# A change to a kernel

A Trainium2 kernel in raw Bass. Each change is traced through the code before it is run; then its result is given, and at the end why.

## The inputs

From the reference program:

~~~python
kernel_name = 'mk_seq_postln_d1_jaxref_r4_7acbf6'
~~~

The reference program's inputs, by name, type and shape:

~~~text
L0_attn_x: float32 [8, 1024, 256]
L0_attn_norm_w: float32 [256]
L0_attn_W_in: float32 [1024, 256]
L0_attn_conv_w: float32 [512, 1, 4]
L0_attn_conv_b: float32 [512]
L0_attn_W_dt: float32 [512, 512]
L0_attn_b_dt: float32 [512]
L0_attn_W_B: float32 [16, 512]
L0_attn_W_C: float32 [16, 512]
L0_attn_A_log: float32 [512, 16]
L0_attn_D_param: float32 [512]
L0_attn_W_out: float32 [256, 512]
L0_attn_residual_scale: float32 []
L0_ffn_w_router: float32 [256, 8]
L0_ffn_w1: float32 [8, 256, 1024]
L0_ffn_b1: float32 [8, 1024]
L0_ffn_w2: float32 [8, 1024, 256]
L0_ffn_b2: float32 [8, 256]
~~~

## The kernel

This version passes the check below. Parts that the changes do not touch are left out, as marked.

~~~python
import numpy as np
import concourse.bass as bass
from concourse import mybir
# ... lines 4 to 9 stand in the diff
AX = mybir.AxisListType
B, L, DM, DI, NS = 8, 1024, 256, 512, 16
E, HF, CAP = 8, 1024, 768
T = 20
# ... lines 14 to 18 left out
def ok(j):
    return 0 <= j < NB
class Router:
    def __init__(self, RB, IO):
# ... lines 23 to 26 left out
        self.mm = RB[:, 3072:3584].rearrange("p (e j) -> p e j", e=8)
# ... lines 28 to 31 left out
class Part:
    def __init__(self, rt, lo, hi):
# ... lines 34 to 40 left out
        self.mm = rt.mm.rearrange("p e (b j) -> p j b e", j=8)[:, lo:hi]
        self.io = rt.io.unsqueeze(1).to_broadcast(self.shape)
    def each(self, t):
        return t.unsqueeze(2).to_broadcast(self.shape)
# ... lines 45 to 48 left out
def probabilities(eng, t, done, k):
    eng.tensor_reduce(t.sum, t.p, AX.X, ALU.add).then_inc(done, 1)
# ... lines 51 to 54 left out
def choice(eng, t, n, done, k):
# ... lines 56 to 60 left out
    eng.scalar_tensor_tensor(t.vl[n], t.vl[n], -100.0, t.io, ALU.mult, ALU.add).then_inc(done, 1)
# ... lines 62 to 65 left out
    if n == 0:
        eng.wait_ge(done, k + 5)
        eng.scalar_tensor_tensor(t.p, t.oh[0], -4.0, t.p, ALU.mult, ALU.add).then_inc(done, 1)
def both_choices(eng, t, done, k):
    eng.wait_ge(done, k)
    oh0, oh1 = [t.oh[n].rearrange("p (j b) e -> p j b e", b=8) for n in range(2)]
    eng.tensor_tensor(t.mm, oh0, oh1, ALU.add).then_inc(done, 1)
EARLY = 7
def ssm_phase(nc, d, YA, X2d, LGd, Bd, Cd, RB, IOE):
    ctx = ExitStack()
    with ctx:
        def sb(name, shape, dt=F32):
            return ctx.enter_context(nc.sbuf_tensor(name, shape, dt))
        def sem(name):
            return ctx.enter_context(nc.semaphore(name))
# ... lines 81 to 84 left out
        WIN = RB[:, 0:2048].rearrange("p (k n) -> p k n", k=2)
        WDT = RB[:, 2048:4096].rearrange("p (k n) -> p k n", k=4)
        WBC = sb("WBC", [128, 4, 64])
        WO = sb("WO", [128, 4, 256])
        WR = sb("WR", [128, 2, 8])
        ID = sb("ID", [128, 128])
        MEAN = sb("MEAN", [128, 128])
        CD = sb("CD", [128, 4, 4, 128])
        SM = sb("SM", [128, 96])
        AS = SM[:, 0:64].rearrange("p (a n) -> p a n", a=4)
        CW = SM[:, 64:80].rearrange("p (a k) -> p a k", a=4)
        PV = SM[:, 80:92].rearrange("p (k a) -> p k a", k=3)
# ... lines 97 to 102 stand in the diff
        XB = sb("XB", [128, 4, 8, 23])
        TA = sb("TA", [128, 4, 8, 20])
        TB = sb("TB", [128, 4, 8, 20])
        XC = sb("XC", [128, 2, 4, 8, 20])
        DX = sb("DX", [128, 2, 4, 8, 21])
# ... lines 108 to 120 stand in the diff
        SQ = sb("SQ", [128, 4, 64])
        SN = sb("SN", [128, 2, 4])
        HALF = sb("HALF", [128, 4])
        FC = sb("FC", [128, 2, 4])
        CAR = sb("CAR", [128, 4, 64])
        PM = ctx.enter_context(nc.psum_tensor("PM", [128, 2048], F32))
        PAZ = ctx.enter_context(nc.psum_tensor("PAZ", [128, 1024], F32))
        PA, PZ = PAZ[:, 0:512], PAZ[:, 512:1024]
        BOTH = PAZ[:].rearrange("p (m n) -> p m n", m=2)[:, :, 0:320]
        YB = [ctx.enter_context(nc.psum_tensor(f"YB{i}", [128, 512], F32)) for i in range(2)]
        s_small, s_wload, s_pre, s_prea = sem("small"), sem("wload"), sem("pre"), sem("prea")
        s_xt = [sem("xt0"), sem("xt1")]
        s_bd = [sem("bd0"), sem("bd1")]
        s_cd = [sem("cd0"), sem("cd1")]
        s_bb = [sem(f"bb{n}") for n in range(2)]
        s_cb = [sem(f"cb{n}") for n in range(2)]
# ... lines 137 to 145 stand in the diff
        s_br, s_ssum, s_cv, s_gt, s_dtp = sem("br"), sem("ssum"), sem("cv"), sem("gt"), sem("dtp")
        s_nrm, s_ys, s_op, s_tr, s_lg = sem("nrm"), sem("ys"), sem("op"), sem("tr"), sem("lg")
        s_xc, s_u, s_sg, s_m1, s_ca, s_scan, s_red = (
            sem("xc"), sem("u"), sem("sg"), sem("m1"), sem("ca"), sem("scan"), sem("red"))
        s_z, s_v, s_bn, s_mv, s_lgs = sem("z"), sem("v"), sem("bn"), sem("mv"), sem("lgs")
# ... lines 151 to 157 stand in the diff
            (WBC[:], d["w_bc"].rearrange("(a p) n -> p a n", p=128)),
            (WO[:], d["w_out"].rearrange("(a p) n -> p a n", p=128)),
            (WR[:], d["w_router"].rearrange("(a p) n -> p a n", p=128)),
        ]
# ... lines 162 to 179 left out
            return 16 * (j // 2 + 1)
        users_pa = [
            (3, s_ms, lambda j: j + 1),
            (2, s_xb, lambda j: j + 1),
# ... lines 184 to 190 stand in the diff
        users_pz = [
            (2, s_xb, lambda j: j + 1),
# ... lines 193 to 199 stand in the diff
            for n in range(1, 3 * len(users)):
                w, m = i + (k - n) // len(users), (k - n) % len(users)
                ahead, done, value = users[m]
                if ok(w + ahead):
# ... lines 204 to 209 left out
        def lg_done(j):
            return 16 * 8 * sum(len(parts(k)) for k in range(j))
        def lg_out(eng, j):
            eng.wait_ge(s_lgs, j + 1)
            for g in range(2):
                for b in range(4):
                    for l, h, r in parts(j):
                        eng.dma_start(LGd[l % 128:l % 128 + h - l, 8 * (l // 128) + 4 * g + b, :],
                                      LGS[20 * b + r:20 * b + r + h - l, g, :]).then_inc(s_lgd, 16)
        def sync_program(eng):
# ... lines 220 to 225 stand in the diff
                    r, u = s // 4, s % 4
                    q = 4 * i + r
                    if s == 0 and ok(i + 4) and i + 4 > 0:
                        j = i + 4
                        if j >= 2:
                            eng.wait_ge(s_xn, j - 1)
                        eng.dma_start(XT[:, j % 2], d["xT"][j]).then_inc(s_xt[j % 2], 16)
# ... lines 233 to 241 left out
                    if u == 1 and 0 <= q + 1 < NQ:
# ... lines 243 to 245 left out
                        if p >= 2:
                            eng.wait_ge(s_hc, 4 * (p - 2) + 4)
# ... lines 248 to 252 left out
                    if s == 1 and i == NB - 1:
                        j = (128 * EARLY - 1 + 10) // T
                        eng.wait_ge(s_lgd, lg_done(j + 1))
# ... lines 256 to 265 left out
                    if s == 11 and ok(i + 2):
                        j = i + 2
                        q0 = (2 * j) % 4
                        for gg in range(2):
                            eng.wait_ge(s_bcs, 4 * j + 1)
                            eng.dma_start(
                                Bd[2 * j:2 * j + 2, gg].rearrange("c n e -> n c e"),
                                BS[:, :, 4 * gg:4 * gg + 4, :].rearrange("n c b t -> n c (b t)")
                            ).then_inc(s_bd[j % 2], 16)
                            eng.wait_ge(s_bcs, 4 * j + 4)
                            eng.dma_start(
                                Cd[2 * j:2 * j + 2, gg].rearrange("c n e -> n c e"),
                                CS[32:48, q0:q0 + 2, 4 * gg:4 * gg + 4, :].rearrange("n c b t -> n c (b t)")
# ... lines 279 to 288 left out
            for n in range(2):
                eng.wait_ge(s_bd[n], two(NB - 2 + n))
                eng.wait_ge(s_cd[n], two(NB - 2 + n))
# ... lines 292 to 298 stand in the diff
            eng.activation(SC[:, 1:2], SC[:, 0:1], ACT.Tanh, scale=0.5).then_inc(s_prea, 1)
            eng.wait_ge(s_pre, PRE_C)
            DUE = [0, 3, 3, 10, 12, 18, 19, 27, 35, 41, 43, 50, 56, 56, 58, 64, 64]
            def exp_a(j, n):
                c = 2 * j + n // 2
                v = decays(c, n % 2).rearrange("p b (a t) -> p b a t", t=cols(c))[:, :, :, 1:cols(c)]
                eng.activation(v, v, ACT.Exp, scale=16.0).then_inc(s_da, 1)
            def last_tanh(n0, n1):
                j, c = NB - 1, NC - 1
                k = cols(c)
                for n in range(n0, n1):
                    a, m = n // 16, n % 16
                    eng.activation(
                        DA[:, c % 4].rearrange("p b a n t -> p b (a n t)")[:, :, 0:64 * k].rearrange(
                            "p b (a n t) -> p b a n t", a=4, n=16)[:, :, a, m, 1:k],
                        DT[:, j % 2, a, :, 10:9 + k], ACT.Tanh, scale=AS[:, a, m:m + 1]).then_inc(s_z64, 1)
            for i in range(-4, NB + 3):
                for s in range(16):
                    q = 4 * i + s // 4
                    if s % 4 == 0 and 1 <= q <= NQ - 2:
                        eng.wait_ge(s_scan, 4 * q)
                        if q >= 2:
                            eng.wait_ge(s_nrm, q - 1)
                        eng.activation(SQ[:], H[:, (q - 1) % 3].rearrange(
                            "p u (a t) -> p u a t", t=11)[:, :, :, 10], ACT.Square).then_inc(s_hsq, 1)
# ... lines 324 to 334 stand in the diff
                        eng.wait_ge(s_ssum, j + 1)
                        if ok(i + 2):
                            eng.wait_ge(s_br, 2 * j - 1)
                        if j > 0:
                            eng.wait_ge(s_xn, j)
                        eng.activation(RST[:], PA[:, 320:480], ACT.Copy).then_inc(s_ms, 1)
                    if s == 1 and ok(i + 2):
                        j = i + 2
                        eng.wait_ge(s_br, 2 * j + 2)
                        if j > 0:
                            eng.wait_ge(s_halo, j)
                        eng.activation(XB[:, :, :, 3:23].rearrange("p (m a) b t -> p m (a b) t", m=2),
                                       BOTH.rearrange("p m (n t) -> p m n t", t=20), ACT.Copy).then_inc(s_xb, 1)
# ... lines 348 to 355 stand in the diff
                    if i == 0 and s == 1:
                        exp_a(0, 3)
                    if i == NB - 1 and s < 8:
# ... lines 359 to 361 left out
                        if s == 7:
                            eng.wait_ge(s_z64, 64 * (NB + 1))
                            exp_a(i, 2)
# ... lines 365 to 371 stand in the diff
                            for a in range(2):
                                eng.activation(TA[:, 2 * m + a].rearrange("p b t -> p (b t)"),
                                               p[:, 160 * a:160 * a + 160], ACT.Exp,
                                               bias=PV[:, 1, 2 * m + a:2 * m + a + 1]).then_inc(s_ex, 1)
                        pv = PZ[:, 320:480].rearrange("p (b c t) -> p c b t", b=8, c=2)
# ... lines 377 to 383 stand in the diff
                                       ACT.Copy).then_inc(s_bcs, 1)
                        eng.activation(CS[32:48, q0 + 1, :, 0:1], pv[32:48, 0, :, 9:10],
                                       ACT.Copy).then_inc(s_bcs, 1)
                        if j >= 1:
                            eng.wait_ge(s_cd[(j - 1) % 2], two(j - 1))
                        eng.activation(CS[32:48, (q0 + 2) % 4, :, 0:1], pv[32:48, 1, :, 9:10],
                                       ACT.Copy).then_inc(s_bcs, 1)
                    if s == 11 and ok(i - 2):
                        j = i - 2
                        eng.wait_ge(s_tr, j + 1)
                        if j > 0:
                            eng.wait_ge(s_lg, j)
                        eng.activation(X2T[:].rearrange("p a b -> p (a b)"), PA[:, 0:320],
                                       ACT.Copy).then_inc(s_x2t, 1)
                    if s == 12:
                        if ok(i + 2):
                            j = i + 2
                            eng.wait_ge(s_min, j + 1)
                            eng.activation(TA[:], TA[:], ACT.Ln, bias=CST[:, 3:4]).then_inc(s_ln, 1)
# ... lines 403 to 406 left out
                        if ok(i + 2):
                            j = i + 2
                            eng.wait_ge(s_ln, j + 1)
                            eng.activation(TA[:], TA[:], ACT.Tanh, bias=CST[:, 2:3], scale=KD).then_inc(s_dth, 1)
                        if ok(i + 3):
                            j = i + 3
                            eng.wait_ge(s_root, j + 1)
                            eng.activation(RST[:], RST[:], ACT.Exp, scale=-0.5).then_inc(s_rs, 1)
                    if s == 14 and ok(i + 1):
                        j = i + 1
                        eng.wait_ge(s_gt, 2 * (j + 1))
# ... lines 418 to 424 stand in the diff
                        for n in range(DUE[s], DUE[s + 1]):
                            a, m = n // 16, n % 16
                            if n == 0:
                                eng.wait_ge(s_dt, j + 1)
                                if j == 0:
                                    eng.wait_ge(s_pre, N_PRE)
# ... lines 431 to 433 left out
                            eng.activation(
                                DA[:, c0 + k0:c0 + k1, :, a, m, 1:11].rearrange("p c b t -> p b c t"),
                                DT[:, j % 2, a].rearrange("p b (c t) -> p b c t", c=2)[:, :, k0:k1], ACT.Tanh,
                                scale=AS[:, a, m:m + 1]).then_inc(s_z64, 1)
                    if s == 15 and ok(i + 1):
                        eng.wait_ge(s_z64, 64 * (i + 2))
# ... lines 440 to 442 left out
                        eng.activation(early.p, early.p, ACT.Exp).then_inc(s_ee, 1)
            lg_out(eng, NB - 1)
            eng.wait_ge(s_lgd, lg_done(NB))
# ... lines 446 to 463 stand in the diff
            eng.memset(DX[:, 0, :, :, 0:1], 0.0).then_inc(s_pre, 1)
            eng.memset(DA[:, 0].rearrange("p b a n t -> p (b a n t)"), 0.0).then_inc(s_pre, 1)
            eng.memset(DA[:, 1:4, :, :, :, 0:1].rearrange("p c b a n t -> p (c b a n) t"), 0.0).then_inc(s_pre, 1)
            eng.wait_ge(s_prea, 2)
            eng.tensor_scalar(AS, AS, -0.5 / (8.0 + 1e-8), None, ALU.mult).then_inc(s_pre, 1)
            eng.wait_ge(s_prea, 3)
            eng.tensor_scalar(SC[:, 0:1], SC[:, 1:2], 0.125, 0.125, ALU.mult, ALU.add).then_inc(s_pre, 1)
            eng.wait_ge(s_pre, N_PRE - 1)
            eng.tensor_scalar(WO[:], WO[:], SC[:, 0:1], None, ALU.mult).then_inc(s_pre, 1)
            def vw(t):
                return t.rearrange("p a b t -> p b a t")
            def dt_x(c):
                j, t = c // 2, slice(10 * (c % 2), 10 * (c % 2) + 10)
                eng.wait_ge(s_dt, j + 1)
                eng.wait_ge(s_xc, j + 1)
# ... lines 479 to 484 left out
            def mult(q, u):
# ... lines 486 to 492 left out
                eng.tensor_tensor(
                    DBX(u)[:, 0:64 * k].rearrange("p (a n t) -> p a n t", a=4, n=16)[:, :, :, 1:k],
                    U(c)[:, :, 4 * g + u, 0:k - 1].unsqueeze(2).to_broadcast([128, 4, 16, k - 1]),
                    BB[:, q % 2, :, u, 0:k - 1].unsqueeze(1).to_broadcast([128, 4, 16, k - 1]), ALU.mult).then_inc(s_m1, 1)
# ... lines 497 to 508 left out
            def scan(q, u):
# ... lines 510 to 512 left out
                if u == 0:
                    if q >= 2:
                        eng.wait_ge(s_da, q - 1)
                    if c == NC - 1:
                        eng.wait_ge(s_slot, 1)
# ... lines 518 to 520 left out
                eng.tensor_tensor_scan(H[:, q % 3, u, 0:n], decays(c, g)[:, u], DBX(u)[:, 0:n], 0.0, ALU.mult,
                                       ALU.add).then_inc(s_scan, 1)
            def norm_sum(q):
# ... lines 524 to 526 left out
                eng.tensor_reduce(SN[:, q % 2], NP(q).rearrange("p (u a) -> p u a", u=4), AX.X,
                                  ALU.add).then_inc(s_red, 1)
            def z_out(q):
# ... lines 530 to 535 left out
                if q % 4 == 0 and j > 0:
                    eng.wait_ge(s_op, j)
                    eng.wait_ge(s_sgh, j)
                eng.wait_ge(s_sg, j + 1)
                eng.tensor_tensor(o, yv, vw(SG[:, j % 2, :, 4 * g:4 * g + 4, 10 * cc:10 * cc + k]),
                                  ALU.mult).then_inc(s_z, 1)
            for i in range(-4, NB + 3):
                live = ok(i)
                for s in range(16):
                    r, u = s // 4, s % 4
                    q = 4 * i + r
                    if s == 6 and ok(i + 2):
                        j = i + 2
                        eng.wait_ge(s_th, j + 1)
                        if j >= 2:
                            eng.wait_ge(s_dtp, 2 * (j - 1))
                            eng.wait_ge(s_dx, j - 1)
                        eng.scalar_tensor_tensor(
                            XC[:, j % 2].rearrange("p (m a) b t -> p m (a b t)", m=2),
                            TB[:].rearrange("p (m a) b t -> p m (a b t)", m=2), 1.0, BOTH,
                            ALU.add, ALU.mult).then_inc(s_xc, 1)
# ... lines 557 to 581 left out
                    if s == 13 and ok(i - 1):
# ... lines 583 to 589 left out
                        eng.scalar_tensor_tensor(
                            VV[:].rearrange("p a b -> p (a b)"), XR[:].rearrange("p a b -> p (a b)"), 2.0,
                            PZ[0:80, :], ALU.mult, ALU.add).then_inc(s_v, 1)
                        eng.wait_ge(s_v, j + 1)
                        for g in range(2):
                            eng.bn_stats(BN[:, g], VV[:, g]).then_inc(s_bn, 1)
                        eng.wait_ge(s_bn, 2 * (j + 1))
                        if j > 0:
# ... lines 598 to 612 stand in the diff
                        if j > 0:
                            eng.wait_ge(s_lgd, lg_done(j))
                        eng.tensor_copy(LGS[:].rearrange("p a b -> p (a b)"), PA[0:80, 320:336]).then_inc(s_lgs, 1)
        def gpsimd_program(eng):
            eng.wait_ge(s_pre, PRE_CV)
            for i in range(-4, NB + 3):
                live = ok(i)
                for s in range(16):
                    r, u = s // 4, s % 4
                    q = 4 * i + r
                    if s == 5 and ok(i + 1):
# ... lines 624 to 626 left out
                        eng.wait_ge(s_xc, j + 1)
                        eng.tensor_tensor(DX[:, j % 2, :, :, 1:21], XC[:, j % 2],
                                          PV[:, 2, :].unsqueeze(2).unsqueeze(3).to_broadcast([128, 4, 8, 20]),
                                          ALU.mult).then_inc(s_dx, 1)
                        if j > 0:
                            eng.tensor_copy(DX[:, j % 2, :, :, 0:1], DX[:, 1 - j % 2, :, :, 20:21]).then_inc(s_dxh, 1)
                    if s == 8 and ok(i + 2) and ok(i + 3):
                        j = i + 2
                        eng.wait_ge(s_cv, 2 * (j + 1))
                        eng.tensor_copy(XB[:, :, :, 0:3], XB[:, :, :, 20:23]).then_inc(s_halo, 1)
                    if s == 14 and ok(i - 1):
                        j = i - 1
                        eng.wait_ge(s_mv, 2 * (j + 1))
                        eng.tensor_scalar(NM[:], MVR[:, :, 0], -1.0, 0.0, ALU.mult, ALU.add).then_inc(s_ve, 1)
                        eng.tensor_scalar(SD[:], MVR[:, :, 1], 1.0, 1e-5, ALU.mult, ALU.add).then_inc(s_ve, 1)
# ... lines 642 to 644 left out
                        for g in range(2):
                            eng.tensor_scalar(VV[:, g], VV[:, g], NM[:, g:g + 1], SD[:, g:g + 1],
                                              ALU.add, ALU.mult).then_inc(s_x2, 1)
                    if s == 10 and ok(i + 2):
                        j = i + 2
                        eng.wait_ge(s_ex, 4 * (j + 1))
                        eng.tensor_scalar(TA[:], TA[:], 1e13, 0.0, ALU.min, ALU.max).then_inc(s_min, 1)
                    if s == 14 and ok(i + 2):
                        j = i + 2
                        eng.wait_ge(s_dth, j + 1)
                        if j >= 2:
# ... lines 656 to 661 stand in the diff
                        if j >= 2:
                            eng.wait_ge(s_z, 4 * (j - 1))
                        eng.tensor_copy(SG[:, j % 2, :, :, 0:1], SG[:, 1 - j % 2, :, :, 20:21]).then_inc(s_sgh, 1)
                    if u == 2 and 1 <= q <= NQ - 2:
# ... lines 666 to 672 left out
                        eng.tensor_tensor(CAR[:], H[:, p % 3].rearrange("p u (a t) -> p u a t", t=11)[:, :, :, 10],
                                          FC[:, p % 2].unsqueeze(2).to_broadcast([128, 4, 64]),
                                          ALU.mult).then_inc(s_car, 1)
                    if s == 14 and ok(i + 3):
# ... lines 677 to 680 left out
                        eng.tensor_tensor(XN[:, j % 2], XT[:, j % 2], RST[:].unsqueeze(1).to_broadcast([128, 2, 160]),
                                          ALU.mult).then_inc(s_xn, 1)
                    if i == NB - 2 and s == 0:
                        k = cols(NC - 1)
                        eng.memset(DA[:, (NC - 1) % 4].rearrange("p b a n t -> p b (a n t)")[:, :, 0:64 * k].rearrange(
                            "p b (a t) -> p b a t", t=k)[:, :, :, 0], 0.0).then_inc(s_slot, 1)
                    if live:
                        k, n = cols(q // 2), rows(q // 2)
                        h = H[:, q % 3, u, 0:64 * k].rearrange("p (a n t) -> p a n t", a=4, n=16)[:, :, :, 0:n]
                        cb = CB[:, q % 2, :, u, 0:n].unsqueeze(1).to_broadcast([128, 4, 16, n])
# ... lines 691 to 693 left out
                        eng.tensor_tensor(h, h, cb, ALU.mult).then_inc(s_hc, 1)
        def tensor_program(eng):
            def y_sum(q, n0, n1):
# ... lines 697 to 701 left out
                if n0 == 0:
                    c, g = q // 2, q % 2
                    j, cc = c // 2, c % 2
                    eng.wait_ge(s_dx, j + 1)
                    if j > 0:
                        eng.wait_ge(s_dxh, j)
                    if q >= 2:
                        eng.wait_ge(s_z, q - 1)
                    if 1 <= q < NQ:
                        eng.wait_ge(s_red, min(q, NQ - 2))
                    eng.matmul(yv, ID[:], DX[:, j % 2, :, 4 * g:4 * g + 4, 10 * cc:10 * cc + w].rearrange(
                        "p a b t -> p b a t"), start=True, stop=False)
                    eng.wait_ge(s_hc, 4 * (q + 1))
                for n in range(n0, n1):
                    mm = eng.matmul(yv, ID[:], hv[:, :, :, n, 0:w], start=False, stop=n == 15)
                mm.then_inc(s_ys, 1)
            def project(j, c0, p):
                for a in range(2):
                    for k in range(2):
                        mm = eng.matmul(p[:, 160 * a:160 * a + 160], WIN[:, k, c0 + 128 * a:c0 + 128 * a + 128],
# ... lines 722 to 734 stand in the diff
                    c = 256 * m + 128 * a
                    for k in range(4):
                        mm = eng.matmul(p[:, 160 * a:160 * a + 160], WDT[:, k, c:c + 128],
                                        XC[:, j % 2, k].rearrange("p b t -> p (b t)"), start=k == 0, stop=k == 3)
                return mm
            eng.wait_ge(s_pre, PRE_C)
            for i in range(-4, NB + 3):
                if i == 0:
                    eng.wait_ge(s_pre, N_PRE)
                for s in range(16):
# ... lines 745 to 748 left out
                    if u == 0 and 1 <= q <= NQ - 2:
                        p = q - 1
                        eng.wait_ge(s_hsq, q)
                        for a in range(2):
                            mm = eng.matmul(NP(p), MEAN[:], SQ[:, :, 32 * a:32 * a + 32], start=a == 0, stop=a == 1)
                        mm.then_inc(s_nrm, 1)
# ... lines 755 to 757 left out
                        y_sum(q - 1, 6, 11)
                    if s == 0 and ok(i + 3):
                        j = i + 3
# ... lines 761 to 767 stand in the diff
                        j = i + 2
                        eng.wait_ge(s_xn, j + 1)
                        if j == 0:
                            eng.wait_ge(s_pre, PRE_W)
                        if not ok(i + 3):
                            wait_free(eng, users_pa, i, BR0)
                        project(j, 0, PA).then_inc(s_br, 1)
# ... lines 775 to 780 left out
                    if s == 3 and ok(i + 2):
                        j = i + 2
                        wait_free(eng, users_pa, i, CV0)
                        conv(j, 0, PA).then_inc(s_cv, 1)
                    if s == 6 and ok(i + 2):
                        j = i + 2
                        eng.wait_ge(s_xc, j + 1)
                        dt_proj(j, 1, PA).then_inc(s_dtp, 1)
                    if s == 7 and ok(i + 2):
                        j = i + 2
                        dt_proj(j, 0, PZ)
                        for k in range(4):
                            mm = eng.matmul(PZ[0:64, 320:480], WBC[:, k, :],
                                            XC[:, j % 2, k].rearrange("p b t -> p (b t)"), start=k == 0, stop=k == 3)
                        mm.then_inc(s_dtp, 1)
                    if s == 9 and ok(i - 2):
# ... lines 797 to 799 left out
                        for g in range(2):
                            for a in range(2):
                                mm = eng.transpose(PA[:, 80 * (2 * g + a):80 * (2 * g + a) + 80],
                                                   VV[:, g, 128 * a:128 * a + 128], ID[0:80, 0:80])
                        mm.then_inc(s_tr, 1)
                    if s == 10 and ok(i - 1):
                        j = i - 1
                        eng.wait_ge(s_z, 4 * (j + 1))
                        wait_free(eng, users_pz, i, OP)
                        zf = Z[:].rearrange("p a b t -> p a (b t)")
                        for g in range(2):
                            for a in range(4):
                                mm = eng.matmul(PZ[0:80, 256 * g:256 * g + 256], zf[:, a, 80 * g:80 * g + 80],
                                                WO[:, a, :], start=a == 0, stop=a == 3)
                        mm.then_inc(s_op, 1)
                    if s == 12 and ok(i - 2):
                        j = i - 2
                        eng.wait_ge(s_x2t, j + 1)
                        wait_free(eng, users_pa, i, GT1)
                        for g in range(2):
                            for a in range(2):
                                mm = eng.matmul(PA[0:80, 320 + 8 * g:328 + 8 * g], X2T[:, 2 * g + a, :], WR[:, a, :],
                                                start=a == 0, stop=a == 1)
                        mm.then_inc(s_lg, 1)
                    if s == 12 and ok(i + 1):
# ... lines 825 to 827 left out
                        project(j, 512, PA).then_inc(s_gt, 1)
# ... lines 829 to 848 left out
def moe_phase(nc, d, YA, X2d, LGd, out, RB):
    ctx = ExitStack()
    with ctx:
        def sb(name, shape, dt=F32):
            return ctx.enter_context(nc.sbuf_tensor(name, shape, dt))
        def sem(name):
            return ctx.enter_context(nc.semaphore("m_" + name))
# ... lines 856 to 860 left out
        XT = sb("XTE", [128, 2, 2, 768])
# ... lines 862 to 865 left out
        GT = sb("GT", [128, 2, 48])
        MC = sb("MC", [128, 456])
        ID, TRI, IOL, TK, IO = MC[:, 0:128], MC[:, 128:256], MC[:, 256:384], MC[:, 384:448], MC[:, 448:456]
# ... lines 869 to 873 left out
        VL, OH, MM, R, PK, EK = rt.vl, rt.oh, rt.mm, rt.r, rt.pk, rt.ek
# ... lines 875 to 880 left out
        SD = sb("SD2", [128, 8, 8])
        NM = sb("NM", [128, 8, 8])
        HALF = sb("HALF2", [128, 8])
        PB = [ctx.enter_context(nc.psum_tensor(f"PE{i}", [128, 512], F32)) for i in range(8)]
        s_ld, s_lg, s_bl, s_rt, s_ra, s_rp, s_gi = (
# ... lines 886 to 940 left out
        def scalar_program(eng):
# ... lines 942 to 959 left out
            for c in range(8):
                eng.wait_ge(s_eq[0], c + 1)
                for j in range(8 * c, 8 * c + 8):
                    eng.activation(HI[:, 0, j, 0:48], HI[:, 0, j, 48:96], ACT.Copy,
                                   scale=TK[:, j:j + 1]).then_inc(s_row[0], 1)
            eng.wait_ge(s_bl, 32)
            for e in range(E):
# ... lines 967 to 972 left out
                for c in range(3):
                    i = 3 * e + c
                    eng.wait_ge(s_ys, i + 1)
                    for h in range(2):
                        eng.activation(YS[:, i % 3, h], YS[:, i % 3, h], ACT.Copy,
                                       scale=GT[:, 1, 2 * i + h:2 * i + h + 1]).then_inc(s_yg, 1)
                load_w(e + 2)
            for b in range(B):
                eng.wait_ge(s_nm, b + 1)
                x = rows(b)
                for j in range(shares(b)[0]):
                    eng.activation(x[:, j], x[:, j], ACT.Identity, bias=NM[:, b, j:j + 1],
                                   scale=SD[:, b, j:j + 1]).then_inc(s_x3a, 1)
# ... lines 986 to 1099 left out
        def gpsimd_program(eng):
# ... lines 1101 to 1138 left out
            for b in range(B):
# ... lines 1140 to 1146 left out
                eng.tensor_tensor(NM[:, b], NM[:, b], SD[:, b], ALU.mult).then_inc(s_nm, 1)
                eng.wait_ge(s_nm, b + 1)
                for j in range(*shares(b)):
                    eng.tensor_scalar(x[:, j], x[:, j], SD[:, b, j:j + 1], NM[:, b, j:j + 1],
                                      ALU.mult, ALU.add).then_inc(s_x3p, 1)
        def tensor_program(eng):
            eng.wait_ge(s_rt, RT_MM)
            eng.wait_ge(s_ld, 16)
            mm = MM.rearrange("p e j -> p (e j)")
            eng.matmul(PB[0][:], TRI, mm, start=True, stop=True).then_inc(s_rp, 1)
            eng.matmul(PB[1][:], ONE[:], mm, start=True, stop=True).then_inc(s_rp, 1)
# ... lines 1158 to 1167 left out
            def turn(e):
                if e >= E:
                    return
                for c in range(3):
# ... lines 1172 to 1175 left out
                    for a in range(2):
                        for h in range(2):
                            t = eng.transpose(bank(n)[:, 256 * a + 128 * h:256 * a + 128 * h + 128],
                                              XR[:, e % 2, 2 * c + h, 128 * a:128 * a + 128], ID)
                    t.then_inc(s_xt, 1)
            turn(0)
            for e in range(E):
                eng.wait_ge(s_wl[e % 2], 32 * (e // 2 + 1))
                eng.wait_ge(s_xtc, 3 * e + 2)
                for m in range(8):
                    for h in range(2):
# ... lines 1187 to 1191 left out
                        for a in range(2):
                            t = eng.matmul(bank(n)[:, 0:384], W1[:, e % 2, a, 128 * m:128 * m + 128],
                                           XT[:, e % 2, a, 384 * h:384 * h + 384], start=a == 0, stop=a == 1)
# ... lines 1195 to 1234 left out
def kernel(**inputs):
    import concourse.bacc as bacc
    from concourse.bass_utils import run_bass_kernel_spmd
    a = {n: np.asarray(v) for n, v in inputs.items()}
    x = a["L0_attn_x"]
    xp = np.zeros((B, LP + 1, DM), np.float32)
    xp[:, 10:10 + L] = x
    xT = xp[:, 1:].reshape(B, NB, T, 2, 128).transpose(1, 4, 3, 0, 2).reshape(NB, 128, 2, B * T)
    wbc = np.zeros((DI, 64), np.float32)
    wbc[:, 0:16] = a["L0_attn_W_B"].T
    wbc[:, 32:48] = a["L0_attn_W_C"].T
    small = np.zeros((128, 96), np.float32)
    small[:, 0:64] = a["L0_attn_A_log"].reshape(4, 128, 16).transpose(1, 0, 2).reshape(128, 64)
    small[:, 64:80] = a["L0_attn_conv_w"].reshape(4, 128, 4).transpose(1, 0, 2).reshape(128, 16)
    for k, n in enumerate(("L0_attn_conv_b", "L0_attn_b_dt", "L0_attn_D_param")):
        small[:, 80 + 4 * k:84 + 4 * k] = a[n].reshape(4, 128).T
    small[:, 92:94] = a["L0_attn_norm_w"].reshape(2, 128).T
    small[:, 94] = a["L0_attn_residual_scale"].reshape(-1)[0]
    arrays = {
        "xT": xT, "xp": xp[:, :LP],
# ... lines 1255 to 1261 stand in the diff
             + np.arange(128)[:, None, None]).reshape(128, 64).astype(np.float32),
            np.broadcast_to(np.arange(8, dtype=np.float32), (128, 8))], 1),
    }
    nc = bacc.Bacc("TRN2", target_bir_lowering=False, num_devices=1)
    feed, d = {}, {}
    for n, v in arrays.items():
        v = np.ascontiguousarray(v)
        feed[f"in_{n}"] = v
        d[n] = nc.dram_tensor(f"in_{n}", v.shape, mybir.dt.from_np(v.dtype), kind="ExternalInput").ap()
# ... lines 1271 to 1274 left out
~~~

## The check

Each version is built for the chip and then run in the instruction-level simulator with its race detector on. The run must end, and the outputs must be finite and agree with the reference within bounds. A version can fail by a data race, a semaphore race, a deadlock, NaN or inf, wrong values, a read of memory that it has not written, or a refusal by the build. The simulator fills memory that was never written with NaN and refuses most reads of bytes that still belong to an earlier tile.

## Change 1, to the kernel above

~~~diff
--- before.py
+++ after.py
@@ -4,6 +4,7 @@
 from contextlib import ExitStack
 F32 = mybir.dt.float32
 I32 = mybir.dt.int32
+BF16 = mybir.dt.bfloat16
 U32 = mybir.dt.uint32
 ALU = mybir.AluOpType
 ACT = mybir.ActivationFunctionType
@@ -97,6 +98,8 @@
         NW = SM[:, 92:94]
         SC = SM[:, 94:96]
         CST = sb("CST", [128, 4])
+        CB3 = sb("CB3", [3, DI], BF16)
+        ONE3 = sb("ONE3", [3, 1], BF16)
         XT = sb("XT", [128, 2, 2, 160])
         XN = sb("XN", [128, 2, 2, 160])
         RST = sb("RST", [128, 160])
@@ -108,13 +111,14 @@
         DT = sb("DT", [128, 2, 4, 8, 20])
         SG = sb("SG", [128, 2, 4, 8, 21])
         Z = sb("Z", [128, 4, 8, 20])
-        BS = sb("BS", [16, 2, 8, 10])
         CS = sb("CS", [64, 4, 8, 10])
+        BS = CS[0:16, 0:2]
         XR = sb("XR", [80, 2, 256])
         VV = sb("VV", [80, 2, 256])
         BN = sb("BN", [80, 2, 6])
         MVR = sb("MVR", [80, 2, 2])
         NM = sb("NME", [80, 2])
+        PUT = NM[0:3, 0:2]
         SD = sb("SD", [80, 2])
         X2T = sb("X2T", [128, 4, 80])
         LGS = sb("LGS", [80, 2, 8])
@@ -137,9 +141,9 @@
         s_xr, s_x2d, s_ya, s_lgd = sem("xr"), sem("x2d"), sem("ya"), sem("lgd")
         s_sq, s_ms, s_root, s_rs, s_xb, s_th, s_ex = (
             sem("sq"), sem("ms"), sem("root"), sem("rs"), sem("xb"), sem("th"), sem("ex"))
-        s_bcs, s_ln, s_dth, s_tg, s_z64, s_da, s_x2t, s_hsq = (
-            sem("bcs"), sem("sp"), sem("dth"), sem("tg"), sem("z64"), sem("da"), sem("x2t"), sem("hsq"))
-        s_halo, s_sgh, s_dx, s_dxh, s_hc, s_slot = sem("halo"), sem("sgh"), sem("dx"), sem("dxh"), sem("hc"), sem("slot")
+        s_bcs, s_ln, s_dth, s_gc, s_z64, s_da, s_x2t, s_hsq = (
+            sem("bcs"), sem("sp"), sem("dth"), sem("gc"), sem("z64"), sem("da"), sem("x2t"), sem("hsq"))
+        s_tg, s_halo, s_sgh, s_dx, s_dxh, s_hc, s_slot = sem("tg"), sem("halo"), sem("sgh"), sem("dx"), sem("dxh"), sem("hc"), sem("slot")
         s_min, s_dt, s_xn, s_pow, s_fac, s_car = (
             sem("min"), sem("dt"), sem("xn"), sem("pow"), sem("fac"), sem("car"))
         s_ve, s_sd, s_x2 = sem("ve"), sem("sd"), sem("x2")
@@ -151,7 +155,7 @@
         s_el, s_er, s_ee = sem("el"), sem("er"), sem("ee")
         early = Part(Router(RB, IOE), 0, EARLY)
         KD = 0.5 / (0.0495 + 1e-8)
-        PRE_C, PRE_CV, PRE_W, N_PRE = 9, 27, 29, 35
+        PRE_C, PRE_CV, PRE_W, N_PRE = 10, 35, 37, 43
         loads = [
             (WIN, d["w_in"].rearrange("(a p) n -> p a n", p=128)),
             (WDT, d["w_dt"].rearrange("(a p) n -> p a n", p=128)),
@@ -184,7 +188,7 @@
             (2, s_xc, lambda j: j + 1),
             (2, s_ex, lambda j: 4 * j + 2),
             (-2, s_x2t, lambda j: j + 1),
-            (1, s_sg, lambda j: j + 1),
+            (1, s_gc, lambda j: 2 * j + 2),
             (-2, s_lgs, lambda j: j + 1),
         ]
         MS, BR0, CV0, DT1, TR, GT1, LG = range(7)
@@ -193,7 +197,7 @@
             (2, s_xc, lambda j: j + 1),
             (2, s_bcs, lambda j: 4 * j + 4),
             (-1, s_v, lambda j: j + 1),
-            (1, s_sg, lambda j: j + 1),
+            (1, s_gc, lambda j: 2 * j + 2),
         ]
         BR1, CV1, DT0, OP, GT0 = range(5)
         def wait_free(eng, users, i, k):
@@ -220,6 +224,7 @@
             eng.dma_start(SM[:], d["small"]).then_inc(s_small, 16)
             eng.dma_start(XT[:, 0], d["xT"][0]).then_inc(s_xt[0], 16)
             eng.dma_start(ID[:], d["ident"]).then_inc(s_small, 16)
+            eng.dma_start(TA[0:3].rearrange("p a b t -> p (a b t)")[:, 0:DI], d["bias3"]).then_inc(s_small, 16)
             eng.dma_start(IOE, d["consts"][:, 448:456]).then_inc(s_el, 16)
             for i in range(-4, NB + 3):
                 for s in range(16):
@@ -292,7 +297,7 @@
         def scalar_program(eng):
             for dst, src in loads:
                 eng.dma_start(dst, src).then_inc(s_wload, 16)
-            eng.wait_ge(s_small, 32)
+            eng.wait_ge(s_small, 48)
             eng.activation(AS, AS, ACT.Tanh, scale=0.5 / (5.0 + 1e-8)).then_inc(s_prea, 1)
             eng.wait_ge(s_prea, 1)
             eng.activation(AS, AS, ACT.Exp, scale=10.0).then_inc(s_prea, 1)
@@ -324,11 +329,9 @@
                     if s == 0 and ok(i + 3):
                         j = i + 3
                         eng.wait_ge(s_xt[j % 2], one(j))
-                        if ok(i):
-                            eng.wait_ge(s_sg, i + 1)
-                        elif ok(i + 1):
-                            eng.wait_ge(s_xc, i + 2)
-                        eng.activation(TB[:, 0:2].rearrange("p a b t -> p a (b t)"), XT[:, j % 2],
+                        if ok(i + 1):
+                            eng.wait_ge(s_dt, i + 2)
+                        eng.activation(TA[:, 0:2].rearrange("p a b t -> p a (b t)"), XT[:, j % 2],
                                        ACT.Square).then_inc(s_sq, 1)
                     if s == 1 and ok(i + 3):
                         j = i + 3
@@ -348,8 +351,8 @@
                     if s == 5 and ok(i + 2):
                         j = i + 2
                         eng.wait_ge(s_cv, 2 * (j + 1))
-                        if ok(i + 3):
-                            eng.wait_ge(s_ssum, j + 2)
+                        if ok(i):
+                            eng.wait_ge(s_sg, i + 1)
                         eng.activation(TB[:].rearrange("p (m a) b t -> p m (a b t)", m=2), BOTH, ACT.Tanh).then_inc(s_th, 1)
                     if s in (1, 3, 5) and 0 < i < NB - 1:
                         exp_a(i, (s + 1) // 2)
@@ -365,7 +368,9 @@
                             exp_a(i, 3)
                     if s == 9 and ok(i + 2):
                         j = i + 2
-                        if j > 0:
+                        if ok(i + 3):
+                            eng.wait_ge(s_ssum, j + 2)
+                        elif j > 0:
                             eng.wait_ge(s_dt, j)
                         for n, (p, m) in enumerate(((PA, 1), (PZ, 0))):
                             eng.wait_ge(s_dtp, 2 * j + n + 1)
@@ -377,7 +382,7 @@
                         q0 = (2 * j) % 4
                         if j >= 1:
                             eng.wait_ge(s_bd[(j - 1) % 2], two(j - 1))
-                        eng.activation(BS[:], pv[0:16], ACT.Copy).then_inc(s_bcs, 1)
+                        eng.activation(BS, pv[0:16], ACT.Copy).then_inc(s_bcs, 1)
                         if j >= 2:
                             eng.wait_ge(s_cd[j % 2], two(j - 2))
                         eng.activation(CS[32:48, q0:q0 + 2, :, 1:10], pv[32:48, :, :, 0:9],
@@ -418,7 +423,12 @@
                         if ok(i + 2):
                             eng.wait_ge(s_xc, j + 2)
                         eng.activation(TB[:].rearrange("p (m a) b t -> p m (a b t)", m=2), BOTH, ACT.Tanh,
-                                       scale=0.5).then_inc(s_tg, 1)
+                                       scale=0.5).then_inc(s_gc, 1)
+                        if j >= 2:
+                            eng.wait_ge(s_z, 4 * (j - 1))
+                            eng.wait_ge(s_sgh, j - 1)
+                        eng.activation(SG[:, j % 2, :, :, 1:21].rearrange("p (m a) b t -> p m (a b) t", m=2),
+                                       BOTH.rearrange("p m (n t) -> p m n t", t=20), ACT.Copy).then_inc(s_gc, 1)
                     if ok(i + 1):
                         j = i + 1
                         c0 = (2 * j) % 4
@@ -446,18 +456,29 @@
         def vector_program(eng):
             eng.memset(MEAN[:], 1.0 / 256).then_inc(s_pre, 1)
             eng.memset(HALF[:], -0.5).then_inc(s_pre, 1)
+            eng.memset(ONE3[:], 1.0).then_inc(s_pre, 1)
             for col, val in enumerate((1e-6, 1e-5, -0.0505 * KD, 1.0)):
                 eng.memset(CST[:, col:col + 1], val).then_inc(s_pre, 1)
             eng.memset(CS[:], 0.0).then_inc(s_pre, 1)
             eng.memset(XB[:, :, :, 0:3], 0.0).then_inc(s_pre, 1)
             eng.memset(SG[:, 0, :, :, 0:1], 0.0).then_inc(s_pre, 1)
-            eng.wait_ge(s_small, 32)
+            eng.wait_ge(s_small, 48)
             eng.tensor_scalar(CW, CW, 0.5, None, ALU.mult).then_inc(s_pre, 1)
-            eng.tensor_scalar(PV[:, 0, :], PV[:, 0, :], 0.5, None, ALU.mult).then_inc(s_pre, 1)
             eng.wait_ge(s_pre, 11)
             for k in range(4):
                 for a in range(4):
                     eng.tensor_scalar(CD[:, k, a], ID[:], CW[:, a, k:k + 1], None, ALU.mult).then_inc(s_pre, 1)
+            rest = TA[0:3].rearrange("p a b t -> p (a b t)")[:, 0:DI]
+            eng.tensor_scalar(rest, rest, 0.5, None, ALU.mult).then_inc(s_pre, 1)
+            eng.tensor_scalar(PUT[:, 0:1], ID[0:3, 0:1], -1.0, None, ALU.add).then_inc(s_pre, 1)
+            eng.tensor_scalar(PUT[:, 1:2], ID[0:3, 2:3], -1.0, None, ALU.mult).then_inc(s_pre, 1)
+            for n in range(2):
+                eng.wait_ge(s_pre, 30 + 2 * n)
+                eng.tensor_copy(CB3[:], rest).then_inc(s_pre, 1)
+                eng.wait_ge(s_pre, 31 + 2 * n)
+                eng.scalar_tensor_tensor(rest, CB3[:], PUT[:, n:n + 1], rest, ALU.mult, ALU.add).then_inc(s_pre, 1)
+            eng.wait_ge(s_pre, 34)
+            eng.tensor_copy(CB3[:], rest).then_inc(s_pre, 1)
             eng.wait_ge(s_wload, W_ALL)
             for k in range(2):
                 eng.tensor_scalar(WIN[:, k], WIN[:, k], NW[:, k:k + 1], None, ALU.mult).then_inc(s_pre, 1)
@@ -598,15 +619,6 @@
                             eng.wait_ge(s_sd, j)
                         for g in range(2):
                             eng.bn_aggr(MVR[:, g], BN[:, g]).then_inc(s_mv, 1)
-                    if s == 15 and ok(i + 1):
-                        j = i + 1
-                        eng.wait_ge(s_tg, j + 1)
-                        if j >= 2:
-                            eng.wait_ge(s_z, 4 * (j - 1))
-                        eng.scalar_tensor_tensor(
-                            SG[:, j % 2, :, :, 1:21].rearrange("p (m a) b t -> p m (a b) t", m=2),
-                            TB[:].rearrange("p (m a) b t -> p m (a b) t", m=2), 1.0,
-                            BOTH.rearrange("p m (n t) -> p m n t", t=20), ALU.add, ALU.mult).then_inc(s_sg, 1)
                     if s == 15 and ok(i - 2):
                         j = i - 2
                         eng.wait_ge(s_lg, j + 1)
@@ -656,6 +668,13 @@
                             eng.wait_ge(s_z64, 64 * (j - 1))
                             eng.wait_ge(s_u, 2 * j - 1)
                         eng.tensor_scalar(DT[:, j % 2], TA[:], 0.0495 / 0.5, 0.0505, ALU.mult, ALU.add).then_inc(s_dt, 1)
+                    if s == 1 and ok(i):
+                        j = i
+                        eng.wait_ge(s_gc, 2 * (j + 1))
+                        eng.tensor_scalar(TB[:], TB[:], 1.0, 1.0, ALU.mult, ALU.add).then_inc(s_tg, 1)
+                        eng.wait_ge(s_tg, j + 1)
+                        sg = SG[:, j % 2, :, :, 1:21].rearrange("p a b t -> p (a b) t")
+                        eng.tensor_tensor(sg, TB[:].rearrange("p a b t -> p (a b) t"), sg, ALU.mult).then_inc(s_sg, 1)
                     if s == 1 and ok(i) and i > 0:
                         j = i
                         eng.wait_ge(s_sg, j)
@@ -722,13 +741,13 @@
                                         XN[:, j % 2, k], start=k == 0, stop=k == 1)
                 return mm
             def conv(j, m, p):
-                eng.matmul(p[:, 0:320].rearrange("p (a n) -> p a n", a=2), ID[:],
-                           PV[:, 0, 2 * m:2 * m + 2].unsqueeze(2).to_broadcast([128, 2, 160]), start=True, stop=False)
                 for a in range(2):
+                    c = 256 * m + 128 * a
+                    o = p[:, 160 * a:160 * a + 160]
+                    eng.matmul(o, CB3[:, c:c + 128], ONE3[:].to_broadcast([3, 160]), start=True, stop=False)
                     for k in range(4):
-                        mm = eng.matmul(p[:, 160 * a:160 * a + 160].rearrange("p (b t) -> p b t", b=8),
-                                        CD[:, k, 2 * m + a], XB[:, 2 * m + a, :, k:k + 20],
-                                        start=False, stop=a == 1 and k == 3)
+                        mm = eng.matmul(o.rearrange("p (b t) -> p b t", b=8), CD[:, k, 2 * m + a],
+                                        XB[:, 2 * m + a, :, k:k + 20], start=False, stop=k == 3)
                 return mm
             def dt_proj(j, m, p):
                 for a in range(2):
@@ -761,7 +780,7 @@
                         eng.wait_ge(s_sq, j + 1)
                         wait_free(eng, users_pa, i, MS)
                         for a in range(2):
-                            mm = eng.matmul(PA[:, 320:480], MEAN[:], TB[:, a].rearrange("p b t -> p (b t)"),
+                            mm = eng.matmul(PA[:, 320:480], MEAN[:], TA[:, a].rearrange("p b t -> p (b t)"),
                                             start=a == 0, stop=a == 1)
                         mm.then_inc(s_ssum, 1)
                     if s == 0 and ok(i + 2):
@@ -1255,7 +1274,7 @@
         "w_in": a["L0_attn_W_in"].T, "w_dt": a["L0_attn_W_dt"].T, "w_bc": wbc, "w_out": a["L0_attn_W_out"].T,
         "small": small, "w_router": a["L0_ffn_w_router"],
         "w1": a["L0_ffn_w1"], "b1": a["L0_ffn_b1"].reshape(E, 8, 128).transpose(2, 0, 1), "w2": a["L0_ffn_w2"], "b2": a["L0_ffn_b2"],
-        "ident": np.eye(128, dtype=np.float32), "consts": np.concatenate([
+        "ident": np.eye(128, dtype=np.float32), "bias3": np.broadcast_to(a["L0_attn_conv_b"], (3, DI)), "consts": np.concatenate([
             np.eye(128, dtype=np.float32), np.triu(np.ones((128, 128), np.float32), 1) - 1,
             np.broadcast_to(np.arange(128, dtype=np.float32), (128, 128)),
             (np.arange(8)[None, :, None] * 128 + 10 + np.arange(B)[None, None, :] * LP
~~~

### Trace

1. Hunks in order.
 - BF16 is named; CB3 [3,512] bf16 and ONE3 [3,1] bf16 are new SBUF tensors.
 - BS becomes a view of CS[0:16, 0:2]; PUT is a view of NM[0:3, 0:2].
 - Semaphore s_gc is new; s_tg is kept but moves to gpsimd.
 - PRE constants become 10, 35, 37, 43.
 - users_pa and users_pz wait on s_gc 2j+2 instead of s_sg j+1.
 - Sync loads bias3 into TA[0:3]; scalar and vector wait s_small 48.
 - Squares go to TA instead of TB; waits are re-pointed at s 0, 5 and 9.
 - The gate at s 14 adds a Copy of BOTH into SG; the vector gate product is removed and two gpsimd ops at s 1 replace it.
 - Vector builds CB3 as three bf16 pieces; conv takes its bias from CB3 x ONE3; the mean matmul reads TA.

2. Count s_pre. Vector: MEAN, HALF, ONE3 = 3; CST 4 gives 7; CS 8, XB 9, SG 10. PRE_C = 10 fits. CW is 11. The removed PV scaling drops one, so `eng.wait_ge(s_pre, 11)` now means CW done. CD: 16 gives 27. rest 28, PUT 29 and 30. n=0: wait 30, copy 31, wait 31, stt 32. n=1: wait 32, copy 33, wait 33, stt 34. Wait 34, copy 35 = PRE_CV. WIN gives 37 = PRE_W. Old N_PRE-PRE_W was 6, and now 43-37 = 6. All agree: the old sequence was 9, 11, 27, 29, 35.

3. Does CB3 hold the right pieces? PUT column 0 = ID[0:3,0]-1 = (0,-1,-1). PUT column 1 = -ID[0:3,2] = (0,0,-1). With v = 0.5b: first copy bf16(v); row 0 keeps v, rows 1 and 2 become v-hi. Second copy: row 2 subtracts its own bf16. Final: rows hi, mid, low. Their sum over K=3 with ones restores v to about 24 bits. The bias was 0.5 times PV[:,0,:] before, so the value agrees. ID[0:3,0:1] is [3,1], covered by s_small 48. PUT as pointer scalar is fp32 at partition 0.

4. Is a race possible on s_small? Three DMAs of 16 increments, all waits at the total 48; no wait sits at an intermediate value in the printed lines. Anything reading SM only waits on the full count.

5. Matmul legality: CB3[:, c:c+128] bf16 [3,128] stationary, ONE3 broadcast [3,160] bf16 moving; both bf16, K=3, output fp32 160 columns. The step-0 broadcast on the free dim is an ordinary pattern; the old code broadcast PV in the same operand position. Groups: each a starts with start=True on its own columns; the a=1 start clears bits of the whole bank after a=0 has stopped, so its data stays. The next matmul for a=1 columns accumulates, since its bits were just set. fp32 CD matmuls mixing with a bf16 one in one group: each matmul has its own pair of same dtypes. Low-precision inputs accumulate in fp32 PSUM. PSUM columns 320:480 are not written here.
 The `-> p (b t)` rearrange on o, `b=8`, gives [128,8,20], matching XB.

6. TA[0:3] use at preload: bias3 is 512 floats and TA has 640 per partition. First other TA writer: Square at s 0, i=-3 (j=0), `TA[:, 0:2]`, on scalar. Is it ordered after vector's last read of rest (s_pre 35)? The scalar program waits `eng.wait_ge(s_pre, PRE_C)` = 10 before its loop. For i=-3, `ok(i + 1)` is ok(-2), false, so no s_dt wait. The other wait is s_xt[0]. So Square j=0 waits only on s_small 48, s_prea, s_pre 10 and xt. Nothing printed between these orders it after vector's 28..35.

7. Do other waits on scalar before that point reach s_pre above 10? Scalar: `eng.wait_ge(s_small, 48)`, AS Tanh, wait s_prea 1, Exp, a left-in-place `eng.activation(SC[:, 1:2]`, wait s_pre PRE_C. In the loop at i=-4: s 0 needs ok(-1), false; s=1 needs ok(-1) and ok(-2); s 12 needs ok(i+2) or ok(i+3), false; nothing runs at all. The hunk header at 324 shows the context immediately before `if s == 0 and ok(i + 3)` as the SQ activation with `.then_inc(s_hsq, 1)`, guarded by q >= 1, which at i=-3 is false. So the s 0 Square at i=-3 is the first loop act. The snippet shown includes all its waits: s_xt, the s_dt guard, then activation.

8. Does s_pre 10 cover the bias ops through order? s_pre 10 is the SG memset, before vector even waits for s_small. Vector then does CW, 16 CD products of [128,128], and then `eng.tensor_scalar(rest, rest, 0.5, ...)` in place on TA[0:3], columns 0:512. Square writes TA[:, 0:2], the first 320 columns on all partitions, including 0:3. Overlap: partitions 0..2, columns 0..319. In the old version TB held the squares and nothing else was there, so PRE_C was enough.

9. Is there an indirect order? s_xt[0] comes from the sync load of XT[:,0], issued second, with no wait on vector. s_prea comes from scalar itself. Vector waits `s_prea` 2 and 3 later than CB3, but those run scalar to vector; scalar does not wait for vector in return before the Square except PRE_C.
 Scalar's table loads and the `loads` DMA issue cost some time, but timing is not order. Vector's reads of rest at 28..35 and scalar's write stand unordered.

10. What would come out in values: scalar has a few small activations, then Square, while vector has 16 products of 128 columns first. Square would very likely land before `rest * 0.5`, so bias rows become x² for columns 0..319; and vector's write of rest would corrupt the squares that the mean matmul reads. A race detector meets the unordered pair whichever comes first. The read side: the mean matmul waits s_sq 1 and reads TA[0:3] too, unordered with vector's in-place writes.

11. Remaining places. BS in CS[0:16,0:2] against CS[32:48]: disjoint partitions; CS memset is counted under 8 ≤ PRE_C. PSUM read at partition 0 and write at partition 0 keep their starts.

12. TA later: Square at i writes TA for j=i+3; wait s_dt i+2 means DT of j=i+1 was read out of TA. At s 9, Exp for j=i+2 waits s_ssum j+2 = i+4, so the mean of j=i+3 has read TA; in the tail `elif` waits s_dt. This closes for j≥0 apart from the bias. At i=-2, Exp j=0 waits s_ssum 2: fine.

13. TB: Tanh at s 5 waits s_sg i+1, done at gpsimd s 1 of i, so the gate product of j=i is finished. Gate Tanh at s 14 waits s_xc j+2. At the ends, ok(i+2) false: TB's last reader is the gate product of j-1; the lines before (418 on) are only partly printed, so s_sg j there is not seen, though no s 5 Tanh intervenes at the last trip.

14. SG: Copy at s 14 waits s_z 4(j-1) and s_sgh j-1, the readers of slot j%2 from j-2. s_sgh j-1 covers the halo copy that reads slot j-2. gpsimd waits s_gc 2(j+1), then multiplies in place; z_out waits s_sg. The halo at s 1 keeps `s_sg, j` ahead. PA and PZ are freed on s_gc 2j+2, after the Copy reads. These close.

15. PUT in NM: gpsimd first writes NM at i=1 or later, after `eng.wait_ge(s_pre, PRE_CV)` = 35, past the last PUT read at 34. gpsimd's TA writers fall under the same wait. Space grows little.

16. Weighing: the pair in steps 6 to 9 is unordered by construction, at the very first trip, on every schedule. Wrong values could follow from the same overlap, but the detector meets the unordered accesses first. Forecast: a data race on TA[0:3] between the scalar Square for j=0 and the vector bias split. The main reservation is an ordering wait in an omitted line, but the printed Square block and preamble are contiguous.

Verdict before the run: it fails with a data race (chance of passing: 6 in 100).

### Result

The version failed with a data race.

~~~text
RaceCondition: Single-core race (core 0)
READ(TA) without proper synchronization with prior op WRITE(TA) which is Activation instruction #9, but this READ is only synchronized with Activation instructions through #0.
Prior Instruction I-3707 : ACT Activation wait:S[xt0]>=16 out=[dt.float32@TA_set:[[640, 128], [1, 320]]] in=[dt.float32@XT_set:[[640, 128], [1, 320]], 0, 1, 0] func=ActivationFunctionType.Square  update:S[sq]++1
Current Instruction I-10391 : DVE TensorScalarPtr out=[dt.float32@TA_set:[[640, 3], [1, 512]]] in=[dt.float32@TA_set:[[640, 3], [1, 512]], 0.5] op0=AluOpType.mult reverse0=False op1=AluOpType.bypass reverse1=False apply_transpose=False is_tensor_scalar_addr=False is_scalar_tensor_tensor=False is_tensor_tensor_scan=False negate_second_output=False  update:S[pre]++1
~~~

## Trying a fix

Steps 6 to 9 found this: I-3707, the first Square, writes TA's 320 columns while I-10391, `rest * 0.5`, uses 512. Scalar must wait for count 35 (PRE_CV). The last gate Tanh, unsettled in step 13, gets an explicit `s_sg` wait too.

~~~diff
--- before.py
+++ after.py
@@ -303,5 +303,5 @@
             eng.activation(AS, AS, ACT.Exp, scale=10.0).then_inc(s_prea, 1)
             eng.activation(SC[:, 1:2], SC[:, 0:1], ACT.Tanh, scale=0.5).then_inc(s_prea, 1)
-            eng.wait_ge(s_pre, PRE_C)
+            eng.wait_ge(s_pre, PRE_CV)
             DUE = [0, 3, 3, 10, 12, 18, 19, 27, 35, 41, 43, 50, 56, 56, 58, 64, 64]
             def exp_a(j, n):
@@ -423,4 +423,6 @@
                         if ok(i + 2):
                             eng.wait_ge(s_xc, j + 2)
+                        else:
+                            eng.wait_ge(s_sg, j)
                         eng.activation(TB[:].rearrange("p (m a) b t -> p m (a b t)", m=2), BOTH, ACT.Tanh,
                                        scale=0.5).then_inc(s_gc, 1)
~~~

Count 35 is the final copy out of `rest`, so every Square follows the split. Vector reaches it on `s_small` and its own counts alone, before any `s_prea` wait, so no cycle arises. The added `s_sg` wait asks for a gpsimd product whose inputs scalar supplied one trip earlier. No space is added. The remaining risk is a second race or wrong value in left-out lines; a pass is likely. Chance of passing: 82 in 100.

The patched version failed with a data race.

~~~text
PsumBankConflict: PSUM bank conflict (core 0): DVE READ(PAZ) and the earlier PE WRITE(PAZ) both use PSUM bank 4, partitions 0-31, and nothing orders them: the earlier instruction is PE instruction #496 and engine DVE is only synchronized with PE instructions through #492. Two engines may not access one 2048-byte PSUM bank within the same 32-partition quadrant at the same time, reads included and whether or not their bytes overlap (here partitions 0-127 on PE and 0-79 on DVE): the bank is one single-ported RAM per partition and the hardware does not arbitrate. On trn2 the NEFF runs to completion and NRT reports TRAINIUM_NC_ERROR_TYPE_PSUM_COLLISION (NRT_EXEC_COMPLETED_WITH_ERR, code 1004), a colliding read can return corrupted data and a colliding Activation or DVE write is mostly dropped; measured for every pairing of a PE write, an Activation read or write and a DVE read or write in one block, clean across quadrants and across banks. Order the two with a semaphore wait, or put them on different banks. (neuron-cc's scheduler fences such pairs, in a pass concourse does not run; Tile s
~~~

### A second try, on top of the first

The first fault is gone; one that it hid shows. The message, cut at its end, has a DVE read of partitions 0-79 in bank 4 against PE #496, with DVE ordered only through #492. This is likely the `LGS` copy at s 15: `s_lg` covers the logits, but at s 12 `project(j, 512, PA)` then issues four matmuls, 493 to 496, into the same bank. Previously the vector gate product ran first and waited on `s_tg`, hence on that projection and the scalar Tanh. Removing that block set it off. Waiting on `s_gt` would leave the copy beside scalar's Tanh and Copy of `BOTH`, which also read this bank. The copy must therefore wait for `s_gc` 2(i+2), the end of both reads, wherever trip i has a gate.

~~~diff
--- before.py
+++ after.py
@@ -627,4 +627,6 @@
                         if j > 0:
                             eng.wait_ge(s_lgd, lg_done(j))
+                        if ok(i + 1):
+                            eng.wait_ge(s_gc, 2 * (i + 2))
                         eng.tensor_copy(LGS[:].rearrange("p a b -> p (a b)"), PA[0:80, 320:336]).then_inc(s_lgs, 1)
         def gpsimd_program(eng):
~~~

The final gate Copy of trip i raises `s_gc` to 2(i+2), after `s_gt` and the Tanh, so both PE and scalar are finished with the bank. Scalar's waits there ask vector for `s_z` 4i and `s_xc` i+3, both due before s 15, and gpsimd for the halo of s 1; no cycle follows. In the last trips no gate exists. Another ordering lost with the old `s_tg` wait could remain in left-out lines, but a pass is likely. Chance of passing: 80 in 100.

The patched version passed the check.

The run confirms both waits together; it was not made on a chip. Count 35 cures the scratch reuse and `s_gc` restores the order lost from the `LGS` copy; other readers of that bank may stand in left-out lines. The gate product stays on gpsimd and the bias stays in `CB3`, but scalar's whole loop now starts after count 35, and from trip 2 vector again waits for the gate's PSUM reads, in front of the `LGS` copy. The added `s_sg` wait was never tested alone and may be more order than needed.

## Why change 1 failed

The Trainium skill's overview calls unsynchronised access to one memory a real hazard, and its PSUM page bars two engines from one bank and quadrant at once, whichever columns they use. Before the change the squares were in TB and the bias came from SM, while the gate product's `s_tg` wait preceded the `LGS` copy on vector. On a chip, bias and squares could corrupt each other (not run).

The trace in hindsight. Steps 6 to 9 decided it, and step 10 guessed the order of the pair. The trace missed the second fault: step 14 checks who frees PA and PZ and says "These close", but does not ask what the removed vector product had ordered for the `LGS` copy behind it.

Four side statements are false; none carries the forecast.
- Step 5, "The `-> p (b t)` rearrange on o": the code has `o.rearrange("p (b t) -> p b t", b=8)`, the other direction; the shape the step gives is right.
- Step 7, "The hunk header at 324 shows the context": that hunk begins at `if s == 0 and ok(i + 3):` itself; the `s_hsq` activation before it stands in the kernel listing.
- Step 13, "the lines before (418 on) are only partly printed": the gate block is printed whole, from `eng.wait_ge(s_gt, 2 * (j + 1))` through the diff, and it holds no `s_sg` wait.
- Step 16, "at the very first trip": Square for j = 0 runs at i = -3, the second trip; step 7 itself finds i = -4 empty.

The first result settles step 16's reservation about an omitted wait. On step 13's TB doubt, the patched version adds an `s_sg` wait there.

To carry over. When start-up code borrows a working buffer as scratch, find each engine's first loop access to that buffer and check that the waits before it, its own or through another engine, place it after the last scratch access that it conflicts with, with guards such as `if ok(i + 1)` evaluated on that trip. When a change moves an instruction to another engine, check what its waits had ordered for the instructions behind it.
